# A change to a kernel

A Trainium2 kernel in raw Bass. Each change is traced through the code before it is run; then its result is given, and at the end why.

## The inputs

From the reference program:

~~~python
kernel_name = 'mk_seq_preln_d4_jaxref_r8_49b393'
~~~

The reference program's inputs, by name, type and shape:

~~~text
L0_attn_x: float32 [2, 512, 256]
L0_attn_Wq: float32 [256, 2048]
L0_attn_bq: float32 [2048]
L0_attn_Wk: float32 [256, 2048]
L0_attn_bk: float32 [2048]
L0_attn_Wv: float32 [256, 2048]
L0_attn_bv: float32 [2048]
L0_attn_Wo: float32 [2048, 256]
L0_attn_bo: float32 [256]
L0_ffn_router: float32 [256, 8]
L0_ffn_w_up_gate: float32 [8, 256, 352]
L0_ffn_w_down: float32 [8, 176, 256]
L0_ffn_shared_w_up_gate: float32 [256, 1408]
L0_ffn_shared_w_down: float32 [704, 256]
L1_attn_ln1_w: float32 [256]
L1_attn_ln1_b: float32 [256]
L1_attn_ln2_w: float32 [256]
L1_attn_ln2_b: float32 [256]
L1_attn_time_decay: float32 [256]
L1_attn_time_first: float32 [256]
L1_attn_tmk: float32 [256]
L1_attn_tmv: float32 [256]
L1_attn_tmr: float32 [256]
L1_attn_Wk: float32 [256, 256]
L1_attn_Wv: float32 [256, 256]
L1_attn_Wr: float32 [256, 256]
L1_attn_Wo: float32 [256, 256]
L1_attn_cmk: float32 [256]
L1_attn_cmr: float32 [256]
L1_attn_Wck: float32 [1024, 256]
L1_attn_Wcv: float32 [256, 1024]
L1_attn_Wcr: float32 [256, 256]
L1_ffn_wg: float32 [256, 8]
L1_ffn_fc1_w: float32 [8, 256, 1024]
L1_ffn_fc1_b: float32 [8, 1024]
L1_ffn_fc2_w: float32 [8, 1024, 256]
L1_ffn_fc2_b: float32 [8, 256]
L2_attn_norm_w: float32 [256]
L2_attn_in_proj_w: float32 [1024, 256]
L2_attn_conv_w: float32 [512, 1, 4]
L2_attn_conv_b: float32 [512]
L2_attn_x_proj_w: float32 [33, 512]
L2_attn_dt_w: float32 [512, 1]
L2_attn_dt_b: float32 [512]
L2_attn_A_log: float32 [512, 16]
L2_attn_D_param: float32 [512]
L2_attn_out_proj_w: float32 [256, 512]
L2_ffn_w_gate_up: float32 [2048, 256]
L2_ffn_w_proj: float32 [256, 1024]
L3_attn_wq: float32 [256, 256]
L3_attn_wk: float32 [256, 64]
L3_attn_wv: float32 [256, 64]
L3_attn_wo: float32 [256, 256]
L3_ffn_Wr: float32 [16, 256]
L3_ffn_bias: float32 [16]
L3_ffn_Wg: float32 [16, 256, 128]
L3_ffn_Wu: float32 [16, 256, 128]
L3_ffn_Wd: float32 [16, 128, 256]
L3_ffn_sWg: float32 [256, 128]
L3_ffn_sWu: float32 [256, 128]
L3_ffn_sWd: float32 [128, 256]
~~~

## The kernel

This version passes the check below. Parts that the changes do not touch are left out, as marked.

~~~python
from contextlib import ExitStack
import concourse.bass as bass
from concourse import mybir
import numpy as np
F32 = mybir.dt.float32
F32R = mybir.dt.float32r
BF16 = mybir.dt.bfloat16
U32 = mybir.dt.uint32
ALU = mybir.AluOpType
ACT = mybir.ActivationFunctionType
AX = mybir.AxisListType
P = 128
BATCH, SEQ, DM = 2, 512, 256
TOK = BATCH * SEQ
TT = TOK // P
KT = DM // P
ST = SEQ // P
LN_EPS = 1e-5
MASKED = -1e30
HEADS0, DH0 = 16, 128
# ... lines 21 to 29 left out
        self.eng, self.sem, self.n = eng, sem, 0
    def step(self, ins):
        ins.then_inc(self.sem, 1)
        self.n = self.n + 1
    def sync(self):
        self.eng.wait_ge(self.sem, self.n)
def build(nc, t, out):
    ctx = ExitStack()
    with ctx:
        def sb(name, shape, dt=F32):
            return fixed.take(name, shape, dt)
        def sem(name):
            return ctx.enter_context(nc.semaphore(name))
        psum = ctx.enter_context(nc.psum_tensor("psum", [P, 8, 512], F32))
        bank = [psum[:, i, :] for i in range(8)]
# ... lines 45 to 47 left out
            def take(self, name, shape, dt=F32):
                here = self.at
                self.at += (int(np.prod(shape[1:])) * mybir.dt.size(dt) + 31) // 32 * 32
                assert self.at <= self.end, (name, self.at - self.start)
                return nc.alloc_sbuf_tensor_at(name, shape, dt, offset=here)
            def fresh(self):
                return Region(self.start, self.end - self.start)
        base = (nc.sbuf_base + 63) // 64 * 64
# ... lines 56 to 59 left out
        def early(n, least):
            return isinstance(n, int) and n < least
        ident = sb("ident", [P, P])
        ident_bf = sb("ident_bf", [P, P], BF16)
        mask_bf = sb("mask_bf", [P, P], BF16)
        ones_row = sb("ones_row", [1, P])
# ... lines 66 to 68 left out
        cols_a = sb("cols_a", [P, 112])
        BQ, BK, BV, FC1B = 0, 16, 32, 48
        bo_row = sb("bo_row", [1, DM])
        maskT_bf = sb("maskT_bf", [P, P], BF16)
        before = sb("before", [P, P], BF16)
# ... lines 74 to 77 left out
        xn = sb("xn", [P, TT, DM])
# ... lines 79 to 85 left out
        s_const = sem("built_by_pool")
# ... lines 87 to 92 left out
        s_norm = sem("ln_tile_normalised")
# ... lines 94 to 110 left out
        rsum = w.take("rsum", [P, ST])
        rinv = w.take("rinv", [P, ST])
# ... lines 113 to 120 stand in the diff
        s_q, s_k, s_v = sem("a0_q_ready"), sem("a0_k_ready"), sem("a0_v_ready")
        s_sc = sem("a0_scores_product")
# ... lines 123 to 131 left out
        s_res = sem("residual_added")
        ADDED = {"a0": 4, "m1": 8, "f1": 12, "m2": 16, "f2": 20, "a3": 24}
# ... lines 134 to 141 left out
        s_xhi = sem("x_high_ready")
        s_xlo = sem("x_low_ready")
# ... lines 144 to 168 left out
        def gated(name, routed, shared, hidden, wo_, before_=None):
# ... lines 170 to 191 left out
        ffn0 = gated("f0", 8, 4, 176, w_odd.fresh())
        CAP0 = int(np.ceil(TOK * 2 / 8 * 1.25))
        HID1 = 4 * DM
        MT = HID1 // P
# ... lines 196 to 219 left out
        w.at = here
# ... lines 221 to 225 left out
        w.at = here
        tm = [w.take(f"m1_t{i}", [P, BATCH, SEQ]) for i in range(6)]
        w.at = here
# ... lines 229 to 233 left out
        w.at = here
# ... lines 235 to 244 left out
        s_w1 = sem("stage_weights_loaded")
# ... lines 246 to 265 left out
        EXPERTS1 = 8
        CAP1 = 2 * TOK // EXPERTS1
        CT = CAP1 // P
        ex = Gated()
        ex.name, ex.routed, ex.experts = "f1", EXPERTS1, EXPERTS1
        w, wo_ = work.fresh(), w_odd.fresh()
# ... lines 272 to 318 stand in the diff
        w6 = w_odd.fresh()
        we, w = w_even.fresh(), work.fresh()
        in_raw = we.take("m2_in_raw", [P, 2 * CT2, DM])
        out_raw = we.take("m2_out_raw", [P, KT, CH2])
        xp_raw = we.take("m2_x_raw", [2 * STATE + 1, CH2])
        A_raw = we.take("m2_A_log", [P, CT2, STATE])
        conv_w = we.take("m2_conv_w", [P, CT2, TAPS])
# ... lines 326 to 343 left out
        w.at = here
        bc_f = w.take("m2_bc_f", [96, TOK])
        bc_rest = w.take("m2_bc_rest", [96, TOK])
        w.at = here
        tmp2 = [w.take(f"m2_tmp{i}", [P, 2, TOK]) for i in range(3)]
        w.at = here
# ... lines 350 to 507 left out
        def _(sp):
# ... lines 509 to 551 left out
            for n in SQUARE1 + ("Wck", "Wcv"):
                sp.dma_start(raw1[n][:], t["L1_attn_" + n].rearrange("(m p) c -> p m c", p=P)).then_inc(s_w1, 16)
# ... lines 554 to 570 stand in the diff
                src = (t["L2_ffn_w_gate_up"].rearrange("(m p) c -> p m c", p=P)[:, 8 * c:8 * c + 8] if c < 2 else
                       t["L2_ffn_w_proj"].rearrange("(m p) c -> p m c", p=P))
# ... lines 573 to 592 stand in the diff
            for N in range(2 * STATE):
# ... lines 594 to 596 left out
                sp.dma_start(c_wide[N % 2][:], c_rows[n:n + 1, :].broadcast_to([P, TOK])).then_inc(s_cw[N % 2], 16)
            sp.wait_ge(s_wt, len(turns1) + len(turns2) + len(turns6))
            for dst, name in ((wq3, "wq"), (wk3, "wk"), (wv3, "wv"), (wo3, "wo")):
                sp.dma_start(dst[:], rows("L3_attn_" + name)).then_inc(s_w1, 16)
# ... lines 601 to 613 left out
            def stack(n):
                g, b, u = n // BATCH, n % BATCH, n % STACKS3
                toks = slice(b * SEQ, (b + 1) * SEQ)
                high, low = (part[32 * (g % 4):32 * (g % 4) + 32, g // 4, toks].bitcast(F32) for part in (q_high3, q_low3))
# ... lines 618 to 642 left out
        def _(pool):
# ... lines 644 to 658 left out
            ch.step(pool.iota(expert_no[:], pattern=[[1, 16]], base=0, channel_multiplier=0,
                              allow_small_or_imprecise_dtypes=True))
            ch.sync()
            ch.step(pool.affine_select(before[:], ones_bf[:], pattern=[[1, P]], base=0, channel_multiplier=-1,
                                       compare_op=ALU.is_gt, fill=0.0))
            ch.step(pool.memset(ones_row[:], 1.0))
            ch.step(pool.memset(ones_col[:], 1.0))
            ch.sync()
            pool.memset(half_neg[:], -0.5).then_inc(s_const, 1)
# ... lines 668 to 711 stand in the diff
                for b in range(BATCH):
                    for m in range(MT):
                        n = b * MT + m
# ... lines 715 to 723 left out
            def spread_and_states():
                pool.wait_ge(s_norm, TT * 8)
# ... lines 726 to 728 left out
                for c in range(3):
                    ins = pool.affine_select(select[:], select[:], pattern=[[-1, 2 * STATE], [0, P]], base=-2 * STATE * c,
                                             channel_multiplier=1, compare_op=ALU.not_equal, fill=1.0)
# ... lines 732 to 746 left out
            def clear_stacks():
# ... lines 748 to 752 left out
                for c in range(2):
                    for u in range(STACKS3):
                        rows = k_stack3[u][96:128]
                        ins = pool.affine_select(rows, rows.bitcast(F32), pattern=[[-1, REP3], [0, SEQ]], base=-REP3 * c,
                                                 channel_multiplier=1, compare_op=ALU.not_equal, fill=-1.0)
# ... lines 758 to 763 left out
            def clear_v():
                pool.wait_ge(s_res, ADDED["f2"])
# ... lines 766 to 768 left out
            def low_parts(g):
                for n, (value, high, low) in enumerate(to_split(g)):
                    pool.wait_ge(s_g_high, g.pieces0 + n + 1)
                    pool.tensor_tensor(low, value, high.bitcast(F32), ALU.subtract).then_inc(s_g_low, 1)
            pool.wait_ge(s_const, 1)
            ln_rstd(0)
            for n in range(1, LNS):
                ln_rstd(n)
                if n == 1:
                    low_parts(ffn0)
# ... lines 779 to 786 stand in the diff
                    clear_stacks()
                    sum_squares()
                if n == 9:
                    clear_v()
# ... lines 791 to 799 stand in the diff
                for b in range(BATCH):
                    for k in range(KT):
                        for j in range(ST):
                            if k == 0:
                                pe.wait_ge(s_norm, TT * n + b * ST + j + 1)
# ... lines 805 to 807 left out
            pe.wait_ge(s_const, 1)
            pe.wait_ge(s_rows, 16 * 5)
            pe.transpose(bank[7][:, 0:112], rows_a[:], ident[0:112, 0:112]).then_inc(s_cols_mm, 1)
# ... lines 811 to 901 left out
            def open_sums(c):
                pe.matmul(bank[c], ones_bf[0:1, :], zero_row[:], start=True, stop=True)
# ... lines 904 to 914 left out
            def count_before(g):
                n = g.ranks * TT * g.routed
                pe.wait_ge(g.s_chosen, g.turn)
# ... lines 918 to 920 left out
            def gated_layer(g):
# ... lines 922 to 928 stand in the diff
                    if isinstance(q, int) and q == 0:
                        return None
                    return half, q - 1, j - back + ST
                def chunks(q):
                    return [(0, g.hidden)] if g.single and isinstance(q, int) and q == g.pairs else list(enumerate(g.rows))
                def gate_up(half, q, j, s):
                    pe.wait_ge(g.s_h, s - 1) if not (isinstance(s, int) and s < 2) else None
# ... lines 936 to 943 left out
                def turn(half, q, j, s):
# ... lines 945 to 962 left out
                def step(half, q, j):
                    stage(gate_up, half, q, j, 0)
                    stage(turn, half, q, j, 1)
                    stage(down, half, q, j, 2)
# ... lines 967 to 1011 left out
            def recurrence1():
# ... lines 1013 to 1039 left out
                                           ck[:, k, b * SEQ:(b + 1) * SEQ], start=(k == 0), stop=(k == KT - 1))
                        mm.then_inc(s_hid_mm, 1)
# ... lines 1042 to 1124 stand in the diff
                turn_weights(turns2)
                for c in range(CT2):
                    mm = pe.transpose(bank[7][:, c * 64:c * 64 + 33], xp_raw[:, c * P:(c + 1) * P], ident[0:33, 0:33])
# ... lines 1128 to 1158 left out
                def add_state(N, c):
                    pe.wait_ge(s_hc, 2 * N + c + 1)
                    for b in range(BATCH):
# ... lines 1162 to 1168 stand in the diff
                        pe.wait_ge(s_y5, 2)
                        pe.wait_ge(s_sz, 2)
                    for c in range(4):
                        open_sums(c)
# ... lines 1173 to 1182 left out
                        project(CT2 + 2 * half + c, 4 + 2 * c, s_z_mm)
# ... lines 1184 to 1197 stand in the diff
                    b, m = n // MT, n % MT
# ... lines 1199 to 1368 left out
        def _(act):
# ... lines 1370 to 1403 left out
                def step(half, q, j):
                    s = g.steps0 + half * steps + q * ST + j
                    e_n = 1 if isinstance(q, int) and q == g.pairs else 2
                    act.wait_ge(g.s_gu, s + 1)
                    act.activation(g.silu[j % 2][:, 0:e_n, :], psum[:, 2 * (j % 2):2 * (j % 2) + e_n, 0:g.hidden],
                                   ACT.Silu).then_inc(g.s_silu, 1)
                    if not (isinstance(q, int) and q == 0 and j == 0):
                        turned(s - 1, (j + 1) % 2, g.pairs if isinstance(q, int) and q == g.pairs and j > 0 else None)
# ... lines 1412 to 1427 left out
            def shifted(m, wname, bname):
                for b in range(BATCH):
                    act.wait_ge(s_turn, KT * BATCH * m + KT * b + 1)
                    act.activation(xp[:, 0, b, 1:], bank[2 * b], ACT.Identity, scale=col_b(wname, 0),
                                   bias=col_b(bname, 0)).then_inc(s_xp[0], 1)
            def recurrence1():
# ... lines 1434 to 1437 left out
                for n, dst in enumerate((kk, vv, sr)):
                    for m in range(KT):
# ... lines 1440 to 1442 left out
                        if n < 2:
                            act.copy(o, src).then_inc(s_kvr, 1)
# ... lines 1445 to 1454 left out
                for n in range(MT * BATCH):
                    act.wait_ge(s_hid_mm, n + 1)
                    if n >= 4:
# ... lines 1458 to 1492 stand in the diff
                act.activation(A_exp[:], A_raw[:], ACT.Exp).then_inc(s_aexp, 1)
# ... lines 1494 to 1496 left out
                for c in range(CT2 + 1):
                    if c < CT2:
# ... lines 1499 to 1501 left out
                        act.copy(xi2[c % 2][:, :, TAPS - 1:], psum[:, 4 + 2 * (c % 2):6 + 2 * (c % 2), :]).then_inc(s_in, 1)
                    if c > 0:
                        act.wait_ge(s_conv, c)
                        act.activation(u2[:, c - 1], u2[:, c - 1], ACT.Silu, bias=col_b("L2_attn_conv_b", c - 1)).then_inc(s_u, 1)
# ... lines 1506 to 1576 left out
        def _(dve):
# ... lines 1578 to 1669 left out
            def wide(small, g):
                return small[:].unsqueeze(2).broadcast_to([P, TT, g.routed])
            def choose(g, positions=True):
# ... lines 1673 to 1677 left out
                if positions:
# ... lines 1679 to 1685 left out
                    for j in range(1, g.ranks * TT):
                        ins = dve.tensor_tensor(g.chosen[:, 1, j], g.chosen[:, 1, j - 1], g.chosen[:, 0, j - 1], ALU.add)
# ... lines 1688 to 1690 left out
                    ins.then_inc(g.s_chosen, 1)
                dve.wait_ge(g.s_exp, g.turn)
# ... lines 1693 to 1696 left out
                ch.step(dve.tensor_tensor(g.small[4][:], g.small[1][:], g.small[3][:], ALU.mult))
                ch.step(dve.tensor_tensor(g.tmp[0][:], g.first[:], wide(g.small[3], g), ALU.mult))
                ch.sync()
                ch.step(dve.tensor_tensor(g.tmp[1][:], g.second[:], wide(g.small[4], g), ALU.mult))
                ch.sync()
# ... lines 1702 to 1708 stand in the diff
                    ch.step(dve.memset(g.h[i][:], 0.0))
                ch.step(dve.memset(g.weight[:, :, g.routed:], 1.0))
                ch.sync()
            g = ffn0
# ... lines 1713 to 1717 left out
            dve.wait_ge(g.s_count, g.turn)
            dve.scalar_tensor_tensor(g.weight[:, :, 0:g.routed], bank[7][:, 0:TT * g.routed].rearrange("p (j e) -> p j e", j=TT),
                                     float(CAP0), g.tmp[2][:], ALU.is_lt, ALU.mult).then_inc(g.s_weight, 1)
            dve.wait_ge(g.s_weight, g.turn)
            def gated_layer(g):
                steps = (g.pairs + g.single) * ST
                def step(half, q, j):
                    s = g.steps0 + half * steps + q * ST + j
                    e_n = 1 if isinstance(q, int) and q == g.pairs else 2
                    dve.wait_ge(g.s_silu, s + 1)
                    for e in range(e_n):
                        ins = dve.scalar_tensor_tensor(
                            g.h[j % 2][:, e * g.hidden:(e + 1) * g.hidden], g.silu[j % 2][:, e, :],
                            g.weight[:, half * ST + j, bass.ds(2 * q + e, 1)],
                            bank[2 * (j % 2) + e][:, g.hidden:2 * g.hidden], ALU.mult, ALU.mult)
                    ins.then_inc(g.s_h, 1)
                    if not (isinstance(q, int) and q == 0 and j == 0):
                        low(s - 1, (j + 1) % 2, g.pairs if isinstance(q, int) and q == g.pairs and j > 0 else None)
# ... lines 1736 to 1764 left out
            def recurrence1():
# ... lines 1766 to 1828 left out
                for c in range(4):
# ... lines 1830 to 1832 left out
                    ch.sync()
# ... lines 1834 to 1906 stand in the diff
                layernorm(6, x, xn, s_res, ADDED["m1"] + 1)
                for j in range(TT):
                    dve.wait_ge(s_norm, TT * 6 + j + 1)
                    ch.step(dve.bn_stats(stats[:, j, :], xn[:, j, :]))
# ... lines 1911 to 2005 left out
                for c in range(4):
                    o = x[:, 2 * c:2 * c + 2, :]
                    dve.wait_ge(s_o5_mm, c + 1)
                    dve.tensor_tensor(o, o, bank[c].rearrange("p (j d) -> p j d", j=2), ALU.add).then_inc(s_res, 1)
            state_space2()
            def ternary2():
# ... lines 2012 to 2018 stand in the diff
                    i = n % 2
# ... lines 2020 to 2025 left out
                    dve.tensor_tensor(h_lo[i][:], h6[i][:], h_hi[i][:].bitcast(F32), ALU.subtract).then_inc(s_hlo, 1)
# ... lines 2027 to 2030 left out
                dve.wait_ge(s_down6, BATCH * MT)
                for j in range(TT):
                    ins = dve.scalar_tensor_tensor(x[:, j, :], bank[j // 2][:, (j % 2) * DM:(j % 2 + 1) * DM], inv6[:, j:j + 1],
# ... lines 2034 to 2073 left out
                def outputs(n):
                    g, b = n // BATCH, n % BATCH
                    dve.wait_ge(s_back3, n + 1)
                    o = bank[7].rearrange("p (t j c) -> p t j c", t=ST, j=REP3)
                    ch.step(dve.reciprocal(rinv3[:], o[:, :, :, DH3]))
                    ch.sync()
                    dve.tensor_tensor(o3[:, b * ST:(b + 1) * ST, g * 32:(g + 1) * 32].rearrange("p t (j c) -> p t j c", j=REP3),
                                      o[:, :, :, 0:DH3], rinv3[:].unsqueeze(3).broadcast_to([P, ST, REP3, DH3]),
                                      ALU.mult).then_inc(s_o3, 1)
# ... lines 2083 to 2145 left out
~~~

## The check

Each version is built for the chip and then run in the instruction-level simulator with its race detector on. The run must end, and the outputs must be finite and agree with the reference within bounds. A version can fail by a data race, a semaphore race, a deadlock, NaN or inf, wrong values, a read of memory that it has not written, or a refusal by the build. The simulator fills memory that was never written with NaN and refuses most reads of bytes that still belong to an earlier tile.

## Change 1, to the kernel above

~~~diff
--- before.py
+++ after.py
@@ -113,8 +113,8 @@
         RT = SEQ // HEADS0
         qo = w.take("qo", [DH0, HEADS0, TOK])
         q_by_column = qo[:].rearrange("p h (b l c) -> p b h l c", b=BATCH, l=RT, c=HEADS0)
-        s_wq0 = [sem(f"a0_q_weights_loaded{u}") for u in range(2)]
-        s_wkv0 = [sem(f"a0_kv_weights_loaded{u}") for u in range(2)]
+        s_wq0 = [sem(f"a0_q_or_f1_fc1_weights_loaded{u}") for u in range(2)]
+        s_wkv0 = [sem(f"a0_kv_or_f1_fc2_weights_loaded{u}") for u in range(2)]
         s_q_all = sem("a0_all_q_stored")
         s_wo0 = sem("a0_out_weights_loaded")
         s_q_mm, s_k_mm, s_v_mm = sem("a0_q_product"), sem("a0_k_product"), sem("a0_v_product")
@@ -272,47 +272,52 @@
         routing(ex, w, wo_, 2)
         fc1 = [wo_.take(f"f1_fc1_{u}", [P, KT, HID1]) for u in range(2)]
         fc2 = [wo_.take(f"f1_fc2_{u}", [P, MT, DM]) for u in range(2)]
-        fc2_b = w.take("f1_fc2_b", [1, EXPERTS1, DM])
-        slot_no = wo_.take("f1_slot_no", [P, CAP1])
+        fc2_b = w.take("f1_fc2_b", [P, EXPERTS1, DM])
+        SLOTS1 = EXPERTS1 * CAP1
+        NOWHERE = 2 * SLOTS1
+        slot_rows = nc.dram_tensor("f1_slot_rows", (SLOTS1, DM), F32, kind="Internal").ap()
+        out_rows = nc.dram_tensor("f1_out_rows", (SLOTS1, DM), F32, kind="Internal").ap()
         GROUP = 64
         CHUNK6 = 8 * DM
         gsum = wo_.take("f2_group_sums", [P, CHUNK6 // GROUP, GROUP // 2])
         w6_t = Region(w_odd.end - 3 * CHUNK6 * 2, 3 * CHUNK6 * 2)
         tern = w6_t.take("f2_ternary", [P, 3, CHUNK6], BF16)
         assert wo_.at <= w6_t.start
-        place = w.take("f1_place", [P, TT, EXPERTS1])
-        xn_parts = [w.take(f"f1_xn_{c}", [P, TT, DM], F32R) for c in ("high", "low")]
-        weight_parts = w.take("f1_weight_parts", [P, TT, EXPERTS1, 2], F32R)
-        weight_high = w.take("f1_weight_high", [P, TT, EXPERTS1], F32R)
-        take = [w.take(f"f1_take{u}", [P, TT, CAP1], F32R) for u in range(2)]
-        giveT = [w.take(f"f1_giveT{u}", [P, TT, CT, P], F32R) for u in range(2)]
-        slot_weight = [w.take(f"f1_slot_weight{u}", [P, CT]) for u in range(2)]
+        position = w.take("f1_position", [P, 2, TT])
+        slot_f = w.take("f1_slot_f", [P, 2, TT])
+        kept = w.take("f1_kept", [P, 2, TT])
+        give_f = w.take("f1_give_f", [P, 2, TT])
+        slot_at = w.take("f1_slot_at", [P, 2 * TT], U32)
+        share = w.take("f1_share", [P, 2, TT])
+        rows_in = [w.take(f"f1_rows_in{u}", [P, CT, DM]) for u in range(2)]
+        taken = w.take("f1_taken", [P, 2, TT, DM])
         slots = [w.take(f"f1_slots{u}", [P, KT, CAP1]) for u in range(2)]
-        bias1 = [w.take(f"f1_bias{u}", [P, MT]) for u in range(2)]
-        hid1 = w.take("f1_hidden", [P, MT, CAP1])
-        eo = [[w.take(f"f1_out_{c}{u}", [P, CT, DM], F32R) for u in range(2)] for c in ("high", "low")]
+        hid1 = [w.take(f"f1_hidden{u}", [P, MT, CAP1]) for u in range(2)]
+        eo = [w.take(f"f1_out{u}", [P, CT, DM]) for u in range(2)]
         raw6 = w.take("f2_raw", [P, 8, DM])
         w_bf = w.take("f2_rounded", [P, CHUNK6], BF16)
         tern2 = w.take("f2_ternary_tmp", [P, CHUNK6], BF16)
         gscale = w.take("f2_group_scale", [P, CHUNK6 // GROUP], BF16)
         gthr = w.take("f2_group_threshold", [P, CHUNK6 // GROUP])
+        gthr_neg = w.take("f2_group_threshold_neg", [P, CHUNK6 // GROUP])
         s_w6 = sem("f2_weights_loaded")
         s_abs = sem("f2_rounded_ready")
         s_tern = sem("f2_ternary_ready")
-        s_fc = [sem(f"f1_expert_loaded{u}") for u in range(2)]
+        s_fc1, FC1_0 = s_wq0, 16 * (HEADS0 // 2)
+        s_fc2, FC2_0 = s_wkv0, 32 * (HEADS0 // 2)
         s_fc2_b = sem("f1_fc2_b_loaded")
-        s_take = sem("f1_take_ready")
-        s_wparts = sem("f1_weight_parts_ready")
-        s_sw_mm, s_sw = sem("f1_slot_weight_product"), sem("f1_slot_weight_ready")
-        s_slots_mm = sem("f1_slots_gathered")
+        s_cleared = sem("f1_slot_rows_cleared")
+        s_at = sem("f1_slots_of_tokens_ready")
+        s_put = sem("f1_tokens_put_in_slots")
+        s_rows_in = [sem(f"f1_rows_loaded{u}") for u in range(2)]
+        s_slots_mm = sem("f1_slots_turned")
         s_slots = sem("f1_slots_ready")
-        s_give_mm = sem("f1_give_turned")
-        s_giveT = sem("f1_giveT_ready")
         s_fc1_mm = sem("f1_fc1_product")
         s_gelu = sem("f1_gelu_ready")
         s_eo_mm = sem("f1_fc2_product")
         s_eo = sem("f1_out_ready")
-        s_comb = sem("f1_combined")
+        s_kept = [sem(f"f1_out_stored{u}") for u in range(2)]
+        s_taken = [sem(f"f1_outputs_taken{u}") for u in range(2)]
         CH2 = 2 * DM
         CT2 = CH2 // P
         STATE, TAPS = 16, 4
@@ -554,17 +559,16 @@
             sp.wait_ge(s_rows_b, 16 * len(ROWS_B))
             sp.wait_ge(ffn0.s_res, 4)
             sp.dma_start(ex.router[:], t["L1_ffn_wg"].rearrange("(k p) e -> p k e", p=P)).then_inc(ex.s_router, 16)
-            def load_expert(e, u):
-                sp.dma_start(fc1[u][:], t["L1_ffn_fc1_w"].rearrange("e (k p) m -> p k e m", p=P)[:, :, bass.ds(e, 1), :]
-                             .rearrange("p k a m -> p k (a m)")).then_inc(s_fc[u], 16)
-                sp.dma_start(fc2[u][:], t["L1_ffn_fc2_w"].rearrange("e (m p) d -> p m e d", p=P)[:, :, bass.ds(e, 1), :]
-                             .rearrange("p m a d -> p m (a d)")).then_inc(s_fc[u], 16)
-            for u in range(2):
-                load_expert(u, u)
-            def load_next(i):
-                for u in range(2):
-                    sp.wait_ge(s_eo_mm, 2 * i + u - 1)
-                    load_expert(2 * i + u, u)
+            def load_fc1(e):
+                sp.dma_start(fc1[e % 2][:], t["L1_ffn_fc1_w"].rearrange("e (k p) m -> p k e m", p=P)[:, :, e, :]).then_inc(s_fc1[e % 2], 16)
+            def load_fc2(e):
+                sp.dma_start(fc2[e % 2][:], t["L1_ffn_fc2_w"].rearrange("e (m p) d -> p m e d", p=P)[:, :, e, :]).then_inc(s_fc2[e % 2], 16)
+            def load_rows(e):
+                sp.dma_start(rows_in[e % 2][:], slot_rows[e * CAP1:(e + 1) * CAP1, :].rearrange("(h p) d -> p h d", p=P)
+                             ).then_inc(s_rows_in[e % 2], 16)
+            for e in range(2):
+                load_fc1(e)
+                load_fc2(e)
             def load_ternary(c):
                 if c:
                     sp.wait_ge(s_abs, c)
@@ -573,20 +577,36 @@
                 dst = raw6[:] if c < 2 else raw6[:].rearrange("p m c -> p (m c)").rearrange("p (m c) -> p m c", m=KT)
                 sp.dma_start(dst, src).then_inc(s_w6, 16)
             sp.wait_ge(s_res, ADDED["m1"])
-            sp.dma_start(fc2_b[:], t["L1_ffn_fc2_b"].rearrange("(a e) d -> a e d", a=1)).then_inc(s_fc2_b, 16)
+            sp.wait_ge(s_at, 1)
+            sp.dma_start(slot_rows.rearrange("(p s) d -> p s d", p=P), taken[:, 0, 0:1, :].broadcast_to([P, 2 * TT, DM])
+                         ).then_inc(s_cleared, 16)
             load_ternary(0)
-            load_next(1)
-            load_ternary(1)
-            load_next(2)
-            load_ternary(2)
-            load_next(3)
-            sp.wait_ge(s_res, ADDED["m1"])
+            sp.dma_start(fc2_b[:], t["L1_ffn_fc2_b"].rearrange("(a e) d -> a e d", a=1).broadcast_to([P, EXPERTS1, DM])).then_inc(s_fc2_b, 16)
             rows = lambda name: t[name].rearrange("(m p) c -> p m c", p=P)
-            sp.dma_start(in_raw[:], rows("L2_attn_in_proj_w")).then_inc(s_w1, 16)
-            sp.dma_start(out_raw[:], rows("L2_attn_out_proj_w")).then_inc(s_w1, 16)
-            sp.dma_start(xp_raw[:], t["L2_attn_x_proj_w"]).then_inc(s_w1, 16)
-            sp.dma_start(A_raw[:], rows("L2_attn_A_log")).then_inc(s_w1, 16)
-            sp.dma_start(conv_w[:], t["L2_attn_conv_w"].rearrange("(m p) a c -> p m (a c)", p=P)).then_inc(s_w1, 16)
+            sp.wait_ge(s_put, 16 * 2 * TT)
+            for e in range(2):
+                load_rows(e)
+            for e in range(EXPERTS1):
+                if e + 2 < EXPERTS1:
+                    sp.wait_ge(s_slots_mm, e + 1)
+                    load_rows(e + 2)
+                    sp.wait_ge(s_fc1_mm, 4 * e + 4)
+                    load_fc1(e + 2)
+                    sp.wait_ge(s_eo_mm, e + 1)
+                    load_fc2(e + 2)
+                sp.wait_ge(s_eo, e + 1)
+                sp.dma_start(out_rows[e * CAP1:(e + 1) * CAP1, :].rearrange("(h p) d -> p h d", p=P), eo[e % 2][:]
+                             ).then_inc(s_kept[e % 2], 16)
+                if e == 0:
+                    load_ternary(1)
+                elif e == 3:
+                    load_ternary(2)
+                elif e == 6:
+                    sp.dma_start(in_raw[:], rows("L2_attn_in_proj_w")).then_inc(s_w1, 16)
+                    sp.dma_start(out_raw[:], rows("L2_attn_out_proj_w")).then_inc(s_w1, 16)
+                    sp.dma_start(xp_raw[:], t["L2_attn_x_proj_w"]).then_inc(s_w1, 16)
+                    sp.dma_start(A_raw[:], rows("L2_attn_A_log")).then_inc(s_w1, 16)
+                    sp.dma_start(conv_w[:], t["L2_attn_conv_w"].rearrange("(m p) a c -> p m (a c)", p=P)).then_inc(s_w1, 16)
             sp.wait_ge(s_bc, 1)
             sp.dma_start(c_rows, bc_f[STATE:2 * STATE, :]).then_inc(s_c_rows, 16)
             sp.wait_ge(s_c_rows, 16)
@@ -668,44 +688,24 @@
             def ln_rstd(n):
                 pool.wait_ge(s_var, n + 1)
                 pool.tensor_tensor(rstd[:], var_eps[:], half_neg[:], ALU.pow).then_inc(s_rstd, 1)
-            def quantise(c):
-                groups = lambda a: a.rearrange("p (g c) -> p g c", c=GROUP)
-                wide = lambda a: a[:].unsqueeze(2).broadcast_to([P, CHUNK6 // GROUP, GROUP])
-                o = tern[:, c]
-                pool.wait_ge(s_w6, 16 * c + 16)
-                pool.tensor_copy(w_bf[:], raw6[:].rearrange("p m c -> p (m c)")).then_inc(s_abs, 1)
-                pool.wait_ge(s_abs, c + 1)
-                ch.step(pool.tensor_scalar(tern2[:], w_bf[:], 0.0, 2.0, ALU.max, ALU.mult))
-                ch.sync()
-                ch.step(pool.tensor_tensor(tern2[:], tern2[:], w_bf[:], ALU.subtract))
-                ch.sync()
-                src, n = groups(tern2[:]), GROUP // 2
-                while n:
-                    ch.step(pool.tensor_tensor(gsum[:, :, 0:n], src[:, :, 0:n], src[:, :, n:2 * n], ALU.add))
-                    ch.sync()
-                    src, n = gsum[:], n // 2
-                ch.step(pool.tensor_scalar(gscale[:], gsum[:, :, 0], 1.0 / GROUP, 1e-8, ALU.mult, ALU.max))
-                ch.sync()
-                ch.step(pool.tensor_scalar(gthr[:], gscale[:], 257 / 512, None, ALU.mult))
-                ch.sync()
-                ch.step(pool.tensor_tensor(groups(o), groups(w_bf[:]), wide(gthr), ALU.subtract))
-                ch.step(pool.tensor_tensor(groups(tern2[:]), groups(w_bf[:]), wide(gthr), ALU.add))
-                ch.sync()
-                ch.step(pool.tensor_scalar(tern2[:], tern2[:], 0.0, None, ALU.is_lt))
-                ch.step(pool.tensor_scalar(o, o, 0.0, None, ALU.is_gt))
-                ch.sync()
-                ch.step(pool.tensor_tensor(o, o, tern2[:], ALU.subtract))
-                ch.sync()
-                ch.step(pool.tensor_tensor(groups(o), groups(o), wide(gscale), ALU.mult))
-                ch.sync()
-                ch.step(pool.tensor_tensor(tern2[:], o, w_bf[:], ALU.subtract))
-                ch.sync()
-                ins = pool.tensor_tensor(o, w_bf[:], tern2[:], ALU.add)
-                if c < 2:
-                    ch.step(ins)
-                    ch.sync()
-                else:
-                    ins.then_inc(s_tern, 1)
+            def put_tokens():
+                pool.wait_ge(s_cleared, 16)
+                pool.wait_ge(s_norm, TT * 6)
+                pool.wait_ge(s_at, 2)
+                for c in range(2 * TT):
+                    pool.indirect_dma_start(out=slot_rows, out_offset=bass.IndirectOffsetOnAxis(ap=slot_at[:, c:c + 1], axis=0),
+                                            in_=xn[:, c % TT, :], in_offset=None, bounds_check=SLOTS1 - 1, oob_is_err=False
+                                            ).then_inc(s_put, 16)
+            def take_outputs():
+                pool.wait_ge(s_at, 3)
+                for u in range(2):
+                    pool.wait_ge(s_kept[u], 16 * (EXPERTS1 // 2))
+                for j in range(TT):
+                    for r in range(2):
+                        c = r * TT + j
+                        pool.indirect_dma_start(out=taken[:, r, j, :], out_offset=None, in_=out_rows,
+                                                in_offset=bass.IndirectOffsetOnAxis(ap=slot_at[:, c:c + 1], axis=0),
+                                                bounds_check=SLOTS1 - 1, oob_is_err=False).then_inc(s_taken[j // ST], 16)
             def sum_squares():
                 pool.wait_ge(s_o5_mm, 4)
                 ch.step(pool.memset(sumsq[:], 0.0))
@@ -779,8 +779,8 @@
                 if n == 10:
                     low_parts(ffn3)
                 if n == 5:
-                    for c in range(3):
-                        quantise(c)
+                    put_tokens()
+                    take_outputs()
                 if n == 7:
                     spread_and_states()
                 if n == 8:
@@ -791,9 +791,6 @@
                 if n == 4:
                     pool.wait_ge(s_x1, 4)
                     pool.tensor_tensor(x[:], x[:], xn[:], ALU.add).then_inc(s_sum, 1)
-                    pool.wait_ge(ffn0.s_res, 4)
-                    pool.iota(slot_no[:], pattern=[[1, CAP1]], base=0, channel_multiplier=0,
-                              allow_small_or_imprecise_dtypes=True).then_inc(s_const, 1)
         @block.tensor
         def _(pe):
             def ln_turn(n, src, m=None):
@@ -922,7 +919,7 @@
                 steps = (g.pairs + g.single) * ST
                 pe.wait_ge(g.s_weight, g.turn)
                 pe.wait_ge(s_g_low, g.pieces0 + KT)
-                pe.wait_ge(s_xlo, 7 if g.half0 else 1)
+                pe.wait_ge(s_xlo, 6 if g.half0 else 1)
                 def at(half, q, j, back):
                     if j >= back:
                         return half, q, j - back
@@ -1042,83 +1039,45 @@
                 pe.wait_ge(s_hid, MT * BATCH)
                 token_major(wT1["Wcv"], hh, 4, MT, s_kv_mm)
             def experts1():
-                pe.wait_ge(s_fc2_b, 16)
-                pe.wait_ge(ex.s_weight, ex.turn)
-                for c in range(4):
-                    open_sums(c)
-                def gather(e, u):
-                    pe.wait_ge(s_take, e + 1)
-                    if not early(e, 1):
-                        pe.wait_ge(s_sw, e)
+                def turn_slots(e):
+                    pe.wait_ge(s_rows_in[e % 2], 16 * (e // 2) + 16)
+                    if e:
+                        pe.wait_ge(s_slots, e)
                     for k in range(KT):
-                        for j in range(TT):
-                            for part in xn_parts:
-                                mm = pe.matmul(bank[4][:, k * CAP1:(k + 1) * CAP1], part[:, j, k * P:(k + 1) * P], take[u][:, j, :],
-                                               start=(j == 0 and part is xn_parts[0]), stop=(j == TT - 1 and part is xn_parts[1]))
+                        for h in range(CT):
+                            mm = pe.transpose(bank[4][:, k * CAP1 + h * P:k * CAP1 + (h + 1) * P],
+                                              rows_in[e % 2][:, h, k * P:(k + 1) * P], ident[:])
                     mm.then_inc(s_slots_mm, 1)
-                def turn_give(e, u):
+                def hidden(e):
+                    pe.wait_ge(s_fc1[e % 2], FC1_0 + 16 * (e // 2) + 16)
+                    pe.wait_ge(s_slots, e + 1)
                     for c in range(4):
-                        if c >= 2:
-                            pe.wait_ge(s_giveT, 4 * e + c - 1)
-                        elif not (isinstance(e, int) and e == 0):
-                            pe.wait_ge(s_gelu, 4 * e + c - 1)
-                        for j in range(2):
-                            for h in range(CT):
-                                mm = pe.transpose(bank[5 + c % 2][:, (j * CT + h) * P:(j * CT + h + 1) * P],
-                                                  take[u][:, 2 * c + j, h * P:(h + 1) * P].bitcast(F32), ident[:])
-                        mm.then_inc(s_give_mm, 1)
-                def expert(i, u, last=False):
-                    e = 2 * i + u
-                    pe.wait_ge(s_fc[u], 32 * i + 32)
-                    pe.wait_ge(s_slots, e + 1)
-                    for h in range(CT):
-                        for j in range(TT):
-                            mm = pe.matmul(bank[4][:, 2 * h:2 * h + 2], take[u][:, j, h * P:(h + 1) * P],
-                                           weight_parts[:, j, bass.ds(e, 1), :].rearrange("p a c -> p (a c)"),
-                                           start=(j == 0), stop=(j == TT - 1))
-                    mm.then_inc(s_sw_mm, 1)
-                    for c in range(4):
-                        if c < 2:
-                            pe.wait_ge(s_giveT, 4 * e + c + 3)
-                        else:
+                        if 4 * e + c >= 2:
                             pe.wait_ge(s_gelu, 4 * e + c - 1)
                         for m in range(2):
                             for k in range(KT):
-                                mm = pe.matmul(bank[5 + c % 2][:, m * CAP1:(m + 1) * CAP1], fc1[u][:, k, (2 * c + m) * P:(2 * c + m + 1) * P],
-                                               slots[u][:, k, :], start=(k == 0), stop=(k == KT - 1))
+                                mm = pe.matmul(bank[5 + c % 2][:, m * CAP1:(m + 1) * CAP1],
+                                               fc1[e % 2][:, k, (2 * c + m) * P:(2 * c + m + 1) * P],
+                                               slots[e % 2][:, k, :], start=(k == 0), stop=(k == KT - 1))
                         mm.then_inc(s_fc1_mm, 1)
-                    if not last:
-                        gather(e + 1, 1 - u)
+                def outputs(e):
+                    pe.wait_ge(s_fc2[e % 2], FC2_0 + 16 * (e // 2) + 16)
                     pe.wait_ge(s_gelu, 4 * e + 4)
-                    if not early(e, 1):
-                        pe.wait_ge(s_eo, 4 * e)
+                    if e >= 2:
+                        pe.wait_ge(s_eo, e - 1)
                     for h in range(CT):
-                        o = bank[7][:, h * DM:(h + 1) * DM]
-                        pe.matmul(o, ones_row[:], fc2_b[:, bass.ds(e, 1), :].rearrange("p a d -> p (a d)"), start=True, stop=False)
                         for m in range(MT):
-                            mm = pe.matmul(o, hid1[:, m, h * P:(h + 1) * P], fc2[u][:, m, :], start=False, stop=(m == MT - 1))
+                            mm = pe.matmul(bank[2 * (e % 2) + h][:, 0:DM], hid1[e % 2][:, m, h * P:(h + 1) * P], fc2[e % 2][:, m, :],
+                                           start=(m == 0), stop=(m == MT - 1))
                     mm.then_inc(s_eo_mm, 1)
-                    if not last:
-                        turn_give(e + 1, 1 - u)
-                    pe.wait_ge(s_eo, 4 * e + 4)
-                    pe.wait_ge(s_giveT, 4 * e + 4)
-                    for j in range(TT):
-                        for h in range(CT):
-                            for part in eo:
-                                mm = pe.matmul(bank[j // 2][:, (j % 2) * DM:(j % 2 + 1) * DM], giveT[u][:, j, h, :], part[u][:, h, :],
-                                               start=False, stop=True, skip_group_check=True)
-                    mm.then_inc(s_comb, 1)
-                pe.wait_ge(s_xlo, 2)
-                gather(0, 0)
-                turn_give(0, 0)
-                pe.wait_ge(s_wparts, 2)
-                for u in range(2):
-                    expert(0, u)
-                with pe.Fori(1, EXPERTS1 // 2 - 1) as i:
-                    for u in range(2):
-                        expert(i, u)
-                for u in range(2):
-                    expert(EXPERTS1 // 2 - 1, u, last=(u == 1))
+                turn_slots(0)
+                for e in range(EXPERTS1):
+                    hidden(e)
+                    if e + 1 < EXPERTS1:
+                        turn_slots(e + 1)
+                    if e:
+                        outputs(e - 1)
+                outputs(EXPERTS1 - 1)
             def state_space2():
                 pe.wait_ge(s_res, ADDED["f1"])
                 pe.wait_ge(s_w1, LOADED["m2"])
@@ -1162,7 +1121,7 @@
                         mm = pe.matmul(bank[2 * c + b], ident[:], hc2[c][:, b, :], start=False, stop=True,
                                        skip_group_check=True)
                     mm.then_inc(s_y_mm, 1)
-                pe.wait_ge(s_const, 3)
+                pe.wait_ge(s_const, 2)
                 pe.wait_ge(s_bc, 2)
                 for half in range(2):
                     if half:
@@ -1184,14 +1143,14 @@
                 pe.wait_ge(s_y5, 4)
                 token_major(outT, u2, 0, CT2, s_o5_mm)
             def ternary2():
-                pe.wait_ge(s_tern, 1)
+                pe.wait_ge(s_tern, 3)
                 pe.wait_ge(s_y5, 4)
                 pe.wait_ge(s_sz, 4)
                 pe.wait_ge(s_res, ADDED["m2"])
                 turn_weights(turns6)
                 pe.wait_ge(s_wt, len(turns1) + len(turns2) + len(turns6))
                 ln_turn(8, xn)
-                pe.wait_ge(s_xlo, 6)
+                pe.wait_ge(s_xlo, 5)
                 for c in range(4):
                     open_sums(c)
                 def gate_up(n):
@@ -1458,35 +1417,27 @@
                         act.wait_ge(s_hid, n - 3)
                     act.activation(relu[n % 4][:], bank[4 + n % 4], ACT.Relu).then_inc(s_relu, 1)
             def experts1():
-                act.wait_ge(s_norm, TT * 6)
-                act.wait_ge(s_res, ADDED["m1"])
-                act.copy(xn_parts[0][:], xn[:]).then_inc(s_xhi, 1)
                 ln_copy(4)
                 act.wait_ge(ex.s_diff, ex.turn)
                 act.activation(ex.small[1][:], ex.small[0][:], ACT.Exp).then_inc(ex.s_exp, 1)
-                def copy_slots(e, u):
+                def copy_slots(e):
                     act.wait_ge(s_slots_mm, e + 1)
-                    act.copy(slots[u][:], bank[4].rearrange("p (k c) -> p k c", k=KT)).then_inc(s_slots, 1)
-                def gelu(e, u):
-                    if not early(e, 1):
-                        act.wait_ge(s_eo_mm, e)
+                    act.copy(slots[e % 2][:], bank[4].rearrange("p (k c) -> p k c", k=KT)).then_inc(s_slots, 1)
+                def gelu(e):
+                    if e >= 2:
+                        act.wait_ge(s_eo_mm, e - 1)
                     for c in range(4):
                         act.wait_ge(s_fc1_mm, 4 * e + c + 1)
                         for m in range(2):
-                            ins = act.activation(hid1[:, 2 * c + m, :], bank[5 + c % 2][:, m * CAP1:(m + 1) * CAP1], ACT.Gelu,
-                                                 bias=bias1[u][:, 2 * c + m:2 * c + m + 1])
+                            at = FC1B + MT * e + 2 * c + m
+                            ins = act.activation(hid1[e % 2][:, 2 * c + m, :], bank[5 + c % 2][:, m * CAP1:(m + 1) * CAP1], ACT.Gelu,
+                                                 bias=cols_a[:, at:at + 1])
                         ins.then_inc(s_gelu, 1)
-                copy_slots(0, 0)
-                for u in range(2):
-                    gelu(u, u)
-                    copy_slots(u + 1, 1 - u)
-                with act.Fori(1, EXPERTS1 // 2 - 1) as i:
-                    for u in range(2):
-                        gelu(2 * i + u, u)
-                        copy_slots(2 * i + u + 1, 1 - u)
-                gelu(EXPERTS1 - 2, 0)
-                copy_slots(EXPERTS1 - 1, 1)
-                gelu(EXPERTS1 - 1, 1)
+                copy_slots(0)
+                for e in range(EXPERTS1):
+                    gelu(e)
+                    if e + 1 < EXPERTS1:
+                        copy_slots(e + 1)
             def state_space2():
                 copy_turned(turns2)
                 act.wait_ge(s_w1, LOADED["m2"])
@@ -1702,7 +1653,7 @@
                 ch.step(dve.tensor_tensor(g.tmp[2][:], g.tmp[0][:], g.tmp[1][:], ALU.add))
                 ch.sync()
             def low_x(g):
-                dve.wait_ge(s_xhi, 7 if g.half0 else 1)
+                dve.wait_ge(s_xhi, 6 if g.half0 else 1)
                 dve.tensor_tensor(g.x_parts[1][:], xnT[:], g.x_parts[0][:].bitcast(F32), ALU.subtract).then_inc(s_xlo, 1)
             def clear(g):
                 for i in range(2):
@@ -1834,73 +1785,81 @@
                     dve.tensor_tensor(x[:, 2 * c:2 * c + 2, :], x[:, 2 * c:2 * c + 2, :], o, ALU.add).then_inc(s_res, 1)
             def experts1():
                 g = ex
+                dve.memset(taken[:, 0, 0, :], 0.0).then_inc(s_at, 1)
                 layernorm(5, x, xn, s_res, ADDED["a0"] + 1)
                 ln_copy(4)
-                dve.wait_ge(s_xhi, 2)
-                dve.tensor_tensor(xn_parts[1][:], xn[:], xn_parts[0][:].bitcast(F32), ALU.subtract).then_inc(s_xlo, 1)
                 choose(g)
-                dve.tensor_copy(weight_high[:], g.tmp[2][:]).then_inc(s_wparts, 1)
-                dve.wait_ge(s_wparts, 1)
-                ch.step(dve.tensor_copy(weight_parts[:, :, :, 0], weight_high[:].bitcast(F32)))
-                dve.tensor_tensor(weight_parts[:, :, :, 1], g.tmp[2][:], weight_high[:].bitcast(F32), ALU.subtract).then_inc(s_wparts, 1)
                 dve.wait_ge(g.s_count, g.turn)
                 counts = bank[7][:, 0:2 * TT * g.routed].rearrange("p (r j e) -> p r j e", r=2, j=TT)
                 for r, one_hot in enumerate((g.first, g.second)):
-                    ch.step(dve.scalar_tensor_tensor(g.tmp[r][:], counts[:, r], float(CAP1), one_hot[:], ALU.is_lt, ALU.mult))
+                    ch.step(dve.tensor_tensor(g.tmp[r][:], counts[:, r], one_hot[:], ALU.mult))
                 ch.sync()
                 for r in range(2):
-                    ch.step(dve.scalar_tensor_tensor(g.tmp[r][:], counts[:, r], 1.0, g.tmp[r][:], ALU.add, ALU.mult))
-                ch.sync()
-                dve.scalar_tensor_tensor(place[:], g.tmp[0][:], -1.0, g.tmp[1][:], ALU.add, ALU.add).then_inc(g.s_weight, 1)
-                dve.wait_ge(g.s_weight, g.turn)
-                dve.wait_ge(s_const, 2)
-                def one_hots(e, u):
-                    if not early(e, 2):
-                        dve.wait_ge(s_sw_mm, e - 1)
-                        dve.wait_ge(s_give_mm, 4 * e - 4)
-                        dve.wait_ge(s_gelu, 4 * e - 4)
-                    dve.tensor_copy(bias1[u][:], cols_a[:, bass.ds(FC1B + MT * e, MT)])
-                    for j in range(TT):
-                        ins = dve.tensor_scalar(take[u][:, j, :], slot_no[:], place[:, j, bass.ds(e, 1)], None, ALU.is_equal)
-                    ins.then_inc(s_take, 1)
-                def copy_turned_give(e, u):
-                    for c in range(4):
-                        dve.wait_ge(s_give_mm, 4 * e + c + 1)
-                        dve.tensor_copy(giveT[u][:, 2 * c:2 * c + 2], bank[5 + c % 2].rearrange("p (j h t) -> p j h t", j=2, h=CT)
-                                        ).then_inc(s_giveT, 1)
-                def expert(i, u, last=False):
-                    e = 2 * i + u
-                    if not last:
-                        one_hots(e + 1, 1 - u)
-                    dve.wait_ge(s_sw_mm, e + 1)
-                    sums = bank[4][:, 0:2 * CT].rearrange("p (h c) -> p h c", c=2)
-                    dve.tensor_reduce(slot_weight[u][:], sums, AX.X, ALU.add).then_inc(s_sw, 1)
-                    dve.wait_ge(s_sw, e + 1)
+                    ch.step(dve.tensor_reduce(position[:, r], g.tmp[r][:], AX.X, ALU.add))
+                ch.sync()
+                ch.step(dve.tensor_scalar(kept[:], position[:], float(CAP1), None, ALU.is_lt))
+                for r in range(2):
+                    ch.step(dve.scalar_tensor_tensor(slot_f[:, r], g.top_f[:, :, r], float(CAP1), position[:, r], ALU.mult, ALU.add))
+                ch.sync()
+                ch.step(dve.scalar_tensor_tensor(give_f[:], kept[:], -float(NOWHERE), slot_f[:], ALU.mult, ALU.add))
+                for r in range(2):
+                    ch.step(dve.tensor_tensor(share[:, r], kept[:, r], g.small[3 + r][:], ALU.mult))
+                ch.sync()
+                dve.tensor_scalar(slot_at[:], give_f[:].rearrange("p r j -> p (r j)"), float(NOWHERE), None, ALU.add).then_inc(s_at, 1)
+                dve.wait_ge(s_cleared, 16)
+                dve.memset(taken[:], 0.0).then_inc(s_at, 1)
+                def quantise(c):
+                    groups = lambda a: a.rearrange("p (g c) -> p g c", c=GROUP)
+                    wide_ = lambda a: a[:].unsqueeze(2).broadcast_to([P, CHUNK6 // GROUP, GROUP])
+                    o = tern[:, c]
+                    dve.wait_ge(s_w6, 16 * c + 16)
+                    dve.tensor_copy(w_bf[:], raw6[:].rearrange("p m c -> p (m c)")).then_inc(s_abs, 1)
+                    dve.wait_ge(s_abs, c + 1)
+                    ch.step(dve.tensor_scalar(tern2[:], w_bf[:], 0.0, 2.0, ALU.max, ALU.mult))
+                    ch.sync()
+                    ch.step(dve.tensor_tensor(tern2[:], tern2[:], w_bf[:], ALU.subtract))
+                    ch.sync()
+                    src, n = groups(tern2[:]), GROUP // 2
+                    while n:
+                        ch.step(dve.tensor_tensor(gsum[:, :, 0:n], src[:, :, 0:n], src[:, :, n:2 * n], ALU.add))
+                        ch.sync()
+                        src, n = gsum[:], n // 2
+                    ch.step(dve.tensor_scalar(gscale[:], gsum[:, :, 0], 1.0 / GROUP, 1e-8, ALU.mult, ALU.max))
+                    ch.sync()
+                    ch.step(dve.tensor_scalar(gthr[:], gscale[:], 257 / 512, None, ALU.mult))
+                    ch.step(dve.tensor_scalar(gthr_neg[:], gscale[:], -257 / 512, None, ALU.mult))
+                    ch.sync()
+                    ch.step(dve.tensor_tensor(groups(o), groups(w_bf[:]), wide_(gthr), ALU.is_gt))
+                    ch.step(dve.tensor_tensor(groups(tern2[:]), groups(w_bf[:]), wide_(gthr_neg), ALU.is_lt))
+                    ch.sync()
+                    ch.step(dve.tensor_tensor(o, o, tern2[:], ALU.subtract))
+                    ch.sync()
+                    ch.step(dve.tensor_tensor(groups(o), groups(o), wide_(gscale), ALU.mult))
+                    ch.sync()
+                    ch.step(dve.tensor_tensor(tern2[:], o, w_bf[:], ALU.subtract))
+                    ch.sync()
+                    dve.tensor_tensor(o, w_bf[:], tern2[:], ALU.add).then_inc(s_tern, 1)
+                    dve.wait_ge(s_tern, c + 1)
+                dve.wait_ge(s_slots_mm, 1)
+                dve.wait_ge(s_fc2_b, 16)
+                for e in range(EXPERTS1):
+                    if e in (0, 1, 4):
+                        quantise((0, 1, 4).index(e))
+                    u = e % 2
                     dve.wait_ge(s_eo_mm, e + 1)
-                    if not early(e, 1):
-                        dve.wait_ge(s_comb, e)
-                    for h in range(CT):
-                        dve.tensor_scalar(eo[0][u][:, h, :], bank[7][:, h * DM:(h + 1) * DM], slot_weight[u][:, h:h + 1], None,
-                                          ALU.mult).then_inc(s_eo, 1)
-                    for h in range(CT):
-                        dve.wait_ge(s_eo, 4 * e + h + 1)
-                        dve.scalar_tensor_tensor(eo[1][u][:, h, :], bank[7][:, h * DM:(h + 1) * DM], slot_weight[u][:, h:h + 1],
-                                                 eo[0][u][:, h, :].bitcast(F32), ALU.mult, ALU.subtract).then_inc(s_eo, 1)
-                    if not last:
-                        copy_turned_give(e + 1, 1 - u)
-                one_hots(0, 0)
-                copy_turned_give(0, 0)
-                for u in range(2):
-                    expert(0, u)
-                with dve.Fori(1, EXPERTS1 // 2 - 1) as i:
-                    for u in range(2):
-                        expert(i, u)
-                for u in range(2):
-                    expert(EXPERTS1 // 2 - 1, u, last=(u == 1))
-                dve.wait_ge(s_comb, EXPERTS1)
+                    if e >= 2:
+                        dve.wait_ge(s_kept[u], 16 * (e // 2))
+                    dve.tensor_tensor(eo[u][:], psum[:, 2 * u:2 * u + 2, 0:DM], fc2_b[:, e:e + 1, :].broadcast_to([P, CT, DM]), ALU.add
+                                      ).then_inc(s_eo, 1)
                 for c in range(4):
-                    o = x[:, 2 * c:2 * c + 2, :]
-                    dve.tensor_tensor(o, o, bank[c].rearrange("p (j d) -> p j d", j=2), ALU.add).then_inc(s_res, 1)
+                    dve.wait_ge(s_taken[c // 2], 16 * 2 * ST)
+                    for r in range(2):
+                        for j in (2 * c, 2 * c + 1):
+                            ins = dve.scalar_tensor_tensor(x[:, j, :], taken[:, r, j, :], share[:, r, j:j + 1], x[:, j, :], ALU.mult, ALU.add)
+                            if r == 0 or j % 2 == 0:
+                                ch.step(ins)
+                        ch.sync()
+                    ins.then_inc(s_res, 1)
             recurrence1()
             experts1()
             def state_space2():
@@ -2012,7 +1971,7 @@
                 layernorm(8, x, xn, s_res, ADDED["f1"] + 1)
                 for b in range(BATCH):
                     for k in range(KT):
-                        dve.wait_ge(s_xhi, 2 + 2 * b + k + 1)
+                        dve.wait_ge(s_xhi, 1 + 2 * b + k + 1)
                         o = slice(b * SEQ, (b + 1) * SEQ)
                         dve.tensor_tensor(x_lo[:, k, o], bank[2 * b + k], x_hi[:, k, o].bitcast(F32), ALU.subtract).then_inc(s_xlo, 1)
                 for n in range(BATCH * MT):
~~~

### Trace

1. Hunks in order.
   - `s_wq0`, `s_wkv0` renamed, later aliased as `s_fc1`, `s_fc2`.
   - Buffers: one-hot takes, gives and split parts go. `slot_rows` and `out_rows` in DRAM, `slot_at`, `share`, `rows_in`, `taken`, a doubled `hid1` and `gthr_neg` come in.
   - SP: fc1, fc2 and rows loaded per expert, a clear of `slot_rows`, stores to `out_rows`, ternary and m2 loads interleaved.
   - Pool: `quantise` leaves; 16 indirect puts and 16 indirect takes arrive; the slot iota leaves.
   - PE: transposes into bank 4, fc1 into banks 5/6, fc2 into banks 0-3; thresholds on `s_xlo`, `s_const`, `s_tern` change.
   - ACT: no `xn_parts` copy; gelu bias straight from `cols_a`.
   - DVE: slot arithmetic, `quantise`, bias add into `eo`, final weighted sum into `x`; `s_xhi` thresholds change.

2. Space. CAP1 = 256, CT = 2, MT = 8, TT = 8. Gone per partition: `xn_parts` 16384, `take` 16384, `giveT` 16384 bytes and small parts; `eo` halves from 8192 to 4096. Added: `taken` 16384, `rows_in` 4096, one more `hid1` 8192, a few hundred small bytes. `fc2_b` stays at 8192, since its size counts only the free dims. The region shrinks, and `w_odd` loses `slot_no`. Semaphores: nine removed, nine added. Nothing overflows.

3. Shifted thresholds. The removed ACT copy was one `s_xhi`, the removed DVE subtract one `s_xlo`. Order was f0:1, experts:2, ternary:3-6, f3:7; now 1, 2-5, 6. The code has 6 for f3, 5 in `ternary2`, `1 + 2 * b + k + 1` in DVE: consistent. `s_const` loses the iota: 3 becomes 2. `s_tern` is now once per chunk, and PE waits for 3. Other waiters on these in left-out lines are not visible.

4. Slot arithmetic. `tmp[r] = counts * one_hot`, reduced over e, gives the rank in the chosen expert. `kept = position < 256`; `slot_f = 256 * top_f + position`. `give_f = slot_f - 4096 * kept`, then `+ 4096`: a kept token has slot_f in 0..2047, a dropped one at least 4096, beyond `bounds_check=SLOTS1 - 1`. Every link has `ch.sync()`. `share` uses `small[3]` and `small[4]`, the weights that `choose` multiplies with first and second. The definition of `top_f` is in a left-out part. Values are integers far below 2^24, hence exact on VectorE.

5. Do unfilled slots or dropped gathers read unwritten bytes? SP waits `s_at` 1 (first row of `taken` zeroed), then writes all 128 x 16 = 2048 rows. Pool waits `s_cleared` 16 before the first put. DVE waits `s_cleared`, zeroes all of `taken`, and only `s_at` 3 releases the gathers. A skipped gather row stays zero with `share` zero. Closed.

6. Does the early `dve.memset(taken[:, 0, 0, :], 0.0)` hit bytes of the recurrence still in use? It stands after the recurrence's last residual adds on DVE, which consume the products of the other engines. DVE's own last read of `o` precedes it on VectorE, whose queue the Trainium skill calls strict FIFO. An overlap would be write-after-read on that one engine, not a stale read. Where `o` lies is left out. The printed lines do not settle this: no wait stands between that read and this write.

7. Puts and rows. Pool waits `s_norm` 48 and `s_at` 2; 16 puts raise `s_put` to 256 = `16 * 2 * TT`, the value SP waits for before `load_rows`. Only the full total is waited for, so sharing by many DMAs is sound. Do the puts collide? Each (expert, position) pair belongs to one token and rank, so kept rows are distinct within and across DMAs; no order among them is needed.

8. PE and ACT by hand. `turn_slots(0)` waits `s_rows_in[0]` 16; ACT copies, `s_slots` = 1; `hidden(0)` waits `s_slots` 1, c = 2 waits `s_gelu` 1, c = 3 waits 2. `turn_slots(1)` waits `s_slots` 1, so bank 4 has been read. `hidden(1)` c = 0 waits `s_gelu` 3: bank 5's last reader, c = 2 of expert 0. Then `turn_slots(2)`, `outputs(0)`. `gelu(2)` waits `s_eo_mm` 1, set by `outputs(0)`, which PE issues before `hidden(2)`: no cycle. `outputs(2)` waits `s_eo` 1 for banks 0-1. Last: `hidden(7)` then `outputs(6)`, `outputs(7)`, waiting `s_gelu` 32. `slots[u]` is rewritten by `copy_slots(e+1)` after `s_slots_mm` e+2, issued behind `hidden(e)` and thus behind `hidden(e-1)`; matmuls complete in order.

9. SP against these. Trip 0: `s_slots_mm` 1, rows 2; `s_fc1_mm` 4, fc1 2; `s_eo_mm` 1, fc2 2; `s_eo` 1, store. PE's `outputs(0)` sits behind `turn_slots(2)`, whose rows load was issued before SP's wait on `s_eo_mm`: no deadlock. `outputs(e)` likewise needs fc1(e+1), loaded a trip earlier. Trip 6 and 7 skip loads; the m2 loads go out at 6, before the layer ends. `s_fc1` base 128 and `s_fc2` base 256 assume eight earlier loads of 16 and 32 per parity, named by `HEADS0 // 2`; the issuing lines are left out.

10. DVE against these. `quantise(0)` needs `s_w6` 16 from `load_ternary(0)`, issued unconditionally. `quantise(1)` at e = 1 needs `load_ternary(1)`, issued after `s_eo` 1; its `s_abs` 1 is already met. `quantise(2)` at e = 4 needs the load after `s_eo` 4. `w_bf` and `tern2` are reused only after `dve.wait_ge(s_tern, c + 1)`. Before `eo[u]` is rewritten at e = 2, `s_kept[0]` 16 is waited for. The bias add has one PSUM input and one SBUF input, legal on VectorE. `w_bf > thr` replaces a rounded subtraction followed by a sign test; equivalent or more exact.

11. Gathers. Pool waits both `s_kept` at 64, four stores each, so `out_rows` is full. Each `s_taken` gets 8 x 16 = 128 = `16 * 2 * ST`, the DVE wait. For c, r = 0 both rows are stepped and synced before r = 1 reads them; the odd r = 1 row carries `s_res`, four in total, matching f1 = 12. Pool blocks meanwhile; the next `ln_rstd(6)` depends on `s_res` f1, after the gathers, so nothing waits on Pool in between.

12. Removed waits. PE's `ex.s_weight` wait guarded bank 7 and `open_sums`; bank 7 is not written in the new experts, and `start=(m == 0)` opens banks 0-3. Bank 4's first transpose follows `s_put`, hence `s_at` 2 and DVE's reading of counts. `fc2_b` is waited for by its new reader, DVE.

13. Weighing. No fault follows from the printed lines. The riskiest new access is the pair of indirect DMAs over DRAM rows cleared or written by SP; `pool.wait_ge(s_cleared, 16)`, `sp.wait_ge(s_put, 16 * 2 * TT)` and the `s_kept` waits close it. The remaining doubts are the left-out counts on renamed semaphores and the early memset. The expected result is a pass.

Verdict before the run: it passes the check (chance of passing: 73 in 100).

### Result

The version deadlocked.

~~~text
DeadlockException: Deadlock detected!
simulate(): machine quiescent with 12 timeline(s) still parked — deadlock:
  The program has branches, so an instruction said to be still to come may never run.
  Core 0: DVE is stuck at I-10400 (EventSemaphore, just before kernel.py:1680): weights_of_tokens_ready (Sem144) is 2 and must be >= 3. Everything found on this core that adds to it has run; DVE I-10398 (TensorCopy, kernel.py:2065) is the last in program order.
  Core 0: PE is stuck at I-5754 (EventSemaphore, just before kernel.py:900): weights_of_tokens_ready (Sem144) is 2 and must be >= 3. Everything found on this core that adds to it has run; DVE I-10398 (TensorCopy, kernel.py:2065) is the last in program order.
  Core 0: ACT is stuck at I-7690 (Activation, 
~~~

## Trying a fix

DVE and PE both wait for `weights_of_tokens_ready` at 3 and find 2, with every increment found already run. The ACT line of the message is cut. `ex` is built with `routing(ex, w, wo_, 2)`, and waits use `g.turn`, so the semaphore is likely shared: f0 raises it to 1, the experts to 2, f3 to 3. The change deleted the `place` instruction, the experts' only printed `.then_inc(g.s_weight, 1)`. The experts no longer wait for it, so they pass; f3 then raises 1 to 2 and waits for 3. Step 12 weighed the removed wait but not the increment. A repair can supply one increment, ordered between the other two. `give_f` fits: it is on DVE, once per layer, and needs a wait before `slot_at` anyway. Lowering f3's turn would alter its other shared counts.

~~~diff
--- before.py
+++ after.py
@@ -1802,5 +1802,6 @@
                     ch.step(dve.scalar_tensor_tensor(slot_f[:, r], g.top_f[:, :, r], float(CAP1), position[:, r], ALU.mult, ALU.add))
                 ch.sync()
-                ch.step(dve.scalar_tensor_tensor(give_f[:], kept[:], -float(NOWHERE), slot_f[:], ALU.mult, ALU.add))
+                dve.scalar_tensor_tensor(give_f[:], kept[:], -float(NOWHERE), slot_f[:], ALU.mult, ALU.add).then_inc(g.s_weight, 1)
+                dve.wait_ge(g.s_weight, g.turn)
                 for r in range(2):
                     ch.step(dve.tensor_tensor(share[:, r], kept[:, r], g.small[3 + r][:], ALU.mult))
~~~

The experts again bring the semaphore to 2, so the last increment brings it to 3 and frees DVE and PE. The new wait covers `give_f` before `slot_at` reads it, and orders this increment before the third. `ch.step` and its count drop together, so `ch.sync()` stays right. No space or semaphore is added. What remains is anything behind the stall: the last layer was not run through and the outputs were not yet compared. Chance of passing: 85 in 100.

The patched version passed the check.

The run confirms that one increment from the experts lets both waits at 3 pass, and that nothing behind the stall fails the check; the patched version was not run on a chip. The patch cures the fault and gives up no part of the change. Its wait stands before the two `share` instructions, which do not read `give_f`, a little more order than needed. The lines that make the three layers share the semaphore are left out; the sharing is inferred from the waits by `g.turn`, the message and the passing run.

## Why change 1 failed

The rule comes from the code and the message: the gated layers wait on one running count, as in `pe.wait_ge(g.s_weight, g.turn)`, so each layer must add its own 1. Before the change the instruction that wrote `place` did so. A chip would hang too: no instruction left can raise the semaphore, and the Trainium skill's page on debugging hangs lists unsatisfiable semaphore waits as a cause.

The trace in hindsight. Step 12 asked what the wait on `ex.s_weight` had guarded, and never asked who else counted on the increment that left with `place`.

Step 3 recounted shifted thresholds for `s_xhi`, `s_xlo`, `s_const` and `s_tern`. `s_weight` lost a step too, with no matching edit to any `turn`, and it is missing from that list.

The printed code showed it, so step 13's "No fault follows from the printed lines" was false. The deleted line ends in `.then_inc(g.s_weight, 1)`, the new `experts1` has none, and `gated_layer` still holds `pe.wait_ge(g.s_weight, g.turn)`. The neighbouring wait `dve.wait_ge(g.s_count, g.turn)` shows the same counting by turn.

Steps 8 to 11 traced the experts layer itself; the failing run got past it to a later layer's wait, so the no-deadlock finding of steps 8 and 9 covered only that layer. The pass of the patched version bears that finding out. The numbers in steps 2, 5 and 7 recount correctly.

To carry over. When a change deletes an instruction that carries a `then_inc`, list every later wait on that semaphore, in other layers too, and recount it; where later layers count by turn, a layer must still add its turn even if nothing inside it waits any more, or the later counts must be lowered to match.
